# A change to a kernel

A Trainium2 kernel in raw Bass. Each change is traced through the code before it is run; then its result is given, and at the end why.

## The inputs

From the reference program:

~~~python
kernel_name = 'mk_adaln_d1_jaxref_r8_50d014'
~~~

The reference program's inputs, by name, type and shape:

~~~text
L0_attn_X: float32 [1, 1024, 256]
L0_attn_W_in: float32 [768, 256]
L0_attn_b_in: float32 [768]
L0_attn_W_out: float32 [256, 256]
L0_attn_b_out: float32 [256]
L0_ffn_w1: float32 [704, 256]
L0_ffn_w2: float32 [704, 256]
L0_ffn_w3: float32 [256, 704]
L0_c: float32 [1, 256]
L0_wmod: float32 [256, 1536]
~~~

## The kernel

This version passes the check below. Parts that the changes do not touch are left out, as marked.

~~~python
from contextlib import ExitStack
import numpy as np
import concourse.bass as bass
from concourse import mybir
F32 = mybir.dt.float32
F32R = mybir.dt.float32r
ALU = mybir.AluOpType
ACT = mybir.ActivationFunctionType
P = 128
S, D = 1024, 256
TILES = S // P
KC = D // P
ROT = D // 2
HALF = ROT // 2
HID = 704
FULL = HID // P
REST = HID - FULL * P
HC = FULL + 1
# ... lines 19 to 26 stand in the diff
MIN_GATE = 0.25
SA, CA, GA, SB, CB, GB = range(6)
def adaln_block(nc, x_in, w_in_t, b_in, b_q_cols, w_out_t, b_out_cols, w1_t, w2_t, w3_t, c_cols, wmod,
                cos_tok, sin_tok, cos_feat, sin_feat, ident_in, out):
    ctx = ExitStack()
    early = ExitStack()
    with ctx:
        def sb(name, shape, dt=F32):
            return ctx.enter_context(nc.sbuf_tensor(name, shape, dt))
        def early_sb(name, shape, dt=F32):
            return early.enter_context(nc.sbuf_tensor(name, shape, dt))
        def sem(name):
            return ctx.enter_context(nc.semaphore(name))
        x = sb("x", [P, TILES, D])
        w1 = sb("w1", [P, KC, HID])
        w2 = sb("w2", [P, KC, HID])
        w3 = sb("w3", [P, HC, D])
        c = sb("c", [P, KC])
        bq = sb("bq", [P, KC])
# ... lines 46 to 52 stand in the diff
        mod = sb("mod", [P, 6, KC])
        scale1 = sb("scale1", [P, KC])
# ... lines 55 to 62 left out
        meanvar = sb("meanvar", [P, 2, TILES, 2])
        var_eps = sb("var_eps", [P, 2, TILES])
        rstd = sb("rstd", [P, 2, TILES])
        xn = sb("xn", [P, TILES, D])
        x1 = sb("x1", [P, TILES, D])
# ... lines 68 to 78 stand in the diff
        w_hi = early_sb("w_hi", [P, KC, 3 * D], F32R)
        w_lo = early_sb("w_lo", [P, KC, 3 * D], F32R)
        w_out = early_sb("w_out", [P, KC, D])
        wm = early_sb("wm", [P, KC, 6 * D])
        cosk = early_sb("cosk", [P, TILES, HALF])
        sink = early_sb("sink", [P, TILES, 2, HALF])
        cosq = early_sb("cosq", [P, S])
        sinq = early_sb("sinq", [P, S])
        brow = early_sb("brow", [P, 2 * D])
        brow_r = early_sb("brow_r", [P, 2 * D], F32R)
# ... lines 89 to 93 left out
        kc = early_sb("kc", [P, 4, 2, HALF])
        ks = early_sb("ks", [P, 4, 2, HALF])
        kr = early_sb("kr", [P, 4, 2, HALF])
        kv = early_sb("kv", [P, TILES, D])
        kv_sum = early_sb("kv_sum", [P, 2, D])
        a = early_sb("a", [P, KC])
        wa = early_sb("wa", [P, KC, D])
# ... lines 101 to 115 stand in the diff
        turn_bank = [[bank[i] for i in (0, 1, 2, 3)], [bank[i] for i in (3, 0, 1, 0)]]
        up_bank = [(bank[4], bank[5]), (bank[6], bank[7]), (bank[2], bank[3])]
        down_bank = [bank[i] for i in (0, 1, 4, 5, 6, 7, 2, 3)]
        x_loaded = [sem(f"x_loaded{i}") for i in range(3)]
        c_loaded, ident_loaded, bcol_loaded, brow_loaded = (
            sem("c_loaded"), sem("ident_loaded"), sem("bcol_loaded"), sem("brow_loaded"))
        wm_a_loaded, wm_ga_loaded, wm_b_loaded = sem("wm_a_loaded"), sem("wm_ga_loaded"), sem("wm_b_loaded")
        w_kv_loaded, w_q_loaded, w_out_loaded = sem("w_kv_loaded"), sem("w_q_loaded"), sem("w_out_loaded")
# ... lines 124 to 131 stand in the diff
        gate_parts, gate_sized, gate_ready, shift_ready, rows_src_ready = (
            sem("gate_parts"), sem("gate_sized"), sem("gate_ready"), sem("shift_ready"), sem("rows_src_ready"))
        rows_spread, rows_ready = sem("rows_spread"), sem("rows_ready")
        stats_ready, aggr_ready, var_ready, rstd_ready = (
            sem("stats_ready"), sem("aggr_ready"), sem("var_ready"), sem("rstd_ready"))
        xn_ready, turned, hm_ready, hm_hi_ready, hm_lo_ready = (
            sem("xn_ready"), sem("turned"), sem("hm_ready"), sem("hm_hi_ready"), sem("hm_lo_ready"))
        w_hi_ready, w_lo_ready, brow_hi_ready, brow_lo_ready = (
            sem("w_hi_ready"), sem("w_lo_ready"), sem("brow_hi_ready"), sem("brow_lo_ready"))
        kv_done, kv_in_ready, squares_done = sem("kv_done"), sem("kv_in_ready"), sem("squares_done")
        rope_k_parts, rope_k_ready, kv_pass_ready, kv_rot_ready = (
            sem("rope_k_parts"), sem("rope_k_ready"), sem("kv_pass_ready"), sem("kv_rot_ready"))
        ssq_min_ready, rnorm_ready, kv_summed = sem("ssq_min_ready"), sem("rnorm_ready"), sem("kv_summed")
        a_summed, a_ready, wa_ready = sem("a_summed"), sem("a_ready"), sem("wa_ready")
        q_rot_done, q_pass_done, qc_ready, qs_ready, q_rot_ready, q_pass_ready = (
            sem("q_rot_done"), sem("q_pass_done"), sem("qc_ready"), sem("qs_ready"), sem("q_rot_ready"),
# ... lines 148 to 156 stand in the diff
        ORDER = [(h, j) for h in range(NH) for j in range(HC)]
        def cols(h):
# ... lines 159 to 164 stand in the diff
        @block.sync
        def _(sp):
            xv = x_in.rearrange("(p t) d -> p t d", t=TILES)
# ... lines 168 to 175 stand in the diff
            sp.dma_start(cosk[:, :, :], cos_tok.rearrange("(p t) d -> p t d", t=TILES)).then_inc(ropek_loaded[0], 16)
# ... lines 177 to 192 stand in the diff
                sp.wait_ge(out_ready, t1)
                sp.dma_start(ov[:, t0:t1, :], x[:, t0:t1, :]).then_inc(out_stored, 16)
            sp.wait_ge(out_stored, 16 * len(stores))
# ... lines 196 to 204 stand in the diff
                shift_c, scale_c = (SA, scale1) if layer == 0 else (SB, scale2)
                if layer == 1:
                    act.wait_ge(hm_lo_ready, PAIRS)
                for k in range(KC):
                    nc.scalar.activation(hm[:, k, pair_cols(i)], turn_bank[layer][i][:, k * 2 * P:(k + 1) * 2 * P],
                                         ACT.Identity, bias=mod[:, shift_c, k:k + 1], scale=scale_c[:, k:k + 1]
                                         ).then_inc(hm_ready, 1)
# ... lines 212 to 214 left out
            act.wait_ge(brow_loaded, 32)
            nc.scalar.activation(brow_r[:, :], brow[:, :], ACT.Identity).then_inc(brow_hi_ready, 1)
            def spread_rows(i, src, r):
# ... lines 218 to 232 stand in the diff
                act.wait_ge(kv_in_ready, t + 1)
                if t > 0:
                    act.wait_ge(squares_done, t)
                nc.scalar.activation(sq_junk[:, :], kv_in[:, t, 0:D], ACT.Square,
                                     accum_out=ssq[:, t:t + 1]).then_inc(squares_done, 1)
                if t in (2, 3):
                    modulate(0, t)
                if t == 4:
                    for r in range(2):
                        spread_rows(1, bank[6][:, r * D:(r + 1) * D], r)
                if t == 6:
# ... lines 244 to 254 stand in the diff
            modulate(1, 1)
            spread_rows(3, misc[:, GB_ROW:GB_ROW + D], 3)
            def hid_hi_part(n):
# ... lines 258 to 260 left out
                nc.scalar.activation(hid_hi[r, j, cols(h)], hid[r, n % 3, :], ACT.Identity).then_inc(hid_hi_ready, 1)
# ... lines 262 to 270 left out
                    modulate(1, n)
            hid_hi_part(len(ORDER) - 1)
# ... lines 273 to 279 stand in the diff
                for t in (2 * i, 2 * i + 1):
                    nc.vector.bn_stats(stats[:, layer, t, :], src[:, t, :]).then_inc(stats_ready, 1)
                for m, t in enumerate((2 * i, 2 * i + 1)):
                    dve.wait_ge(stats_ready, n + m + 1)
                    nc.vector.bn_aggr(meanvar[:, layer, t, :], stats[:, layer, t, :]).then_inc(aggr_ready, 1)
# ... lines 285 to 296 stand in the diff
                dve.wait_ge(hm_ready, KC * n)
                nc.vector.tensor_copy(hm_hi[:, :, cs], hm[:, :, cs]).then_inc(hm_hi_ready, 1)
                dve.wait_ge(hm_hi_ready, n)
                nc.vector.tensor_tensor(hm_lo[:, :, cs], hm[:, :, cs], hm_hi[:, :, cs].bitcast(F32), ALU.subtract
                                        ).then_inc(hm_lo_ready, 1)
            def w_hi_part(cs):
                nc.vector.tensor_copy(w_hi[:, :, cs], w_in[:, :, cs]).then_inc(w_hi_ready, 1)
# ... lines 304 to 307 left out
            def gate(n, v, r):
                g, s = mod[:, v, :], n
                nc.vector.tensor_scalar(gate_sign[:, s, :], g, 0.0, 2.0, ALU.is_ge, ALU.mult).then_inc(gate_parts, 1)
# ... lines 311 to 315 left out
                nc.vector.scalar_tensor_tensor(rows_src[:, r, :], gate_sign[:, s, :], -1.0, gate_size[:, s, :],
                                               ALU.add, ALU.mult).then_inc(gate_ready, 1)
            def misc_cols(v0, v1):
                return misc[:, MOD0 + v0 * KC:MOD0 + v1 * KC]
            dve.wait_ge(x_loaded[0], 16)
            norm_stats(0, 0)
            dve.wait_ge(sig_c_ready, 1)
# ... lines 323 to 330 stand in the diff
            nc.vector.tensor_scalar(scale1[:, :], misc_cols(CA, GA), 1.0, None, ALU.add).then_inc(mod_a_ready, 1)
            nc.vector.tensor_copy(mod[:, SA, :], misc_cols(SA, CA)).then_inc(mod_a_ready, 1)
            split_hm(0, 0)
            w_lo_part(1, slice(0, 2 * D))
            split_hm(0, 1)
            dve.wait_ge(brow_hi_ready, 1)
            nc.vector.tensor_tensor(brow_r[32:33, :], brow[32:33, :], brow_r[32:33, :].bitcast(F32), ALU.subtract
                                    ).then_inc(brow_lo_ready, 1)
# ... lines 339 to 346 stand in the diff
            dve.wait_ge(mod_a_ready, 2)
            nc.vector.tensor_tensor(shift[:, :], mod[:, SA, :], bo[:, :], ALU.add).then_inc(shift_ready, 1)
            dve.wait_ge(mod_ga_ready, 1)
            gate(0, GA, 2)
            dve.wait_ge(gate_ready, 1)
            dve.wait_ge(shift_ready, 1)
            nc.vector.tensor_tensor(rows_src[:, 0, :], rows_src[:, 2, :], scale1[:, :], ALU.mult
                                    ).then_inc(rows_src_ready, 1)
            nc.vector.tensor_tensor(rows_src[:, 1, :], rows_src[:, 2, :], shift[:, :], ALU.mult
                                    ).then_inc(rows_src_ready, 1)
            def threshold(i):
                dve.wait_ge(gamma_summed, i + 1)
# ... lines 359 to 372 stand in the diff
                if i == 0:
                    dve.wait_ge(ropek_loaded[0], 16)
                    dve.wait_ge(ropek_loaded[1], 16)
                if i >= 2:
                    dve.wait_ge(rope_k_ready, i - 1)
                kk = kv_in[:, ts, 0:ROT].rearrange("p t (a d) -> p t a d", a=2)
                nc.vector.tensor_tensor(kc[:, s, :, :], kk, cosk[:, ts, :].unsqueeze(2).to_broadcast([P, 2, 2, HALF]),
                                        ALU.mult).then_inc(rope_k_parts, 1)
                for e in range(2):
                    nc.vector.tensor_tensor(ks[:, s, e, :], kk[:, :, 1 - e, :], sink[:, ts, e, :], ALU.mult
                                            ).then_inc(rope_k_parts, 1)
                nc.vector.tensor_tensor(kv[:, ts, ROT:], kv_in[:, ts, ROT:D], kv_in[:, ts, D + ROT:], ALU.mult
                                        ).then_inc(kv_pass_ready, 1)
            def norm_guard(i):
                dve.wait_ge(squares_done, 2 * i + 2)
# ... lines 388 to 397 stand in the diff
                dve.wait_ge(kv_pass_ready, i + 1)
                dve.wait_ge(rnorm_ready, i + 1)
                for e in range(2):
                    t = 2 * i + e
                    if i == 0:
                        nc.vector.tensor_scalar(kv_sum[:, e, :], kv[:, t, :], rnorm[:, t:t + 1], None, ALU.mult
                                                ).then_inc(kv_summed, 1)
                    else:
                        dve.wait_ge(kv_summed, t - 1)
                        nc.vector.scalar_tensor_tensor(kv_sum[:, e, :], kv[:, t, :], rnorm[:, t:t + 1],
                                                       kv_sum[:, e, :], ALU.mult, ALU.add).then_inc(kv_summed, 1)
# ... lines 409 to 417 stand in the diff
                    split_hm(0, 3)
                    dve.wait_ge(w_q_loaded, 16)
                    w_hi_part(slice(2 * D, 3 * D))
# ... lines 421 to 431 stand in the diff
                                               ALU.add, ALU.mult).then_inc(qc_ready, 1)
            def q_sin(h):
                for a0, b0 in ((HALF, 0), (0, HALF)):
                    nc.vector.scalar_tensor_tensor(qs[b0:b0 + HALF, h, :], q_bank[h][0][a0:a0 + HALF, :],
                                                   bq[a0:a0 + HALF, 0:1], sinq[a0:a0 + HALF, cols(h)],
                                                   ALU.add, ALU.mult).then_inc(qs_ready, 1)
# ... lines 438 to 456 stand in the diff
                pair = x1[:, 2 * i:2 * i + 2, :].rearrange("p t d -> p (t d)")
                nc.vector.tensor_tensor(pair, y_bank[i][:, :], pair, ALU.add).then_inc(x1_ready, 1)
# ... lines 459 to 486 stand in the diff
                r = unit_rows(j)
                dve.wait_ge(sig_ready, n + 1)
                if n >= 3:
                    dve.wait_ge(hid_lo_ready, n - 2)
                    dve.wait_ge(hid_hi_ready, n - 2)
                src = second[:, :] if j < FULL else first[REST:P, :]
                nc.vector.tensor_tensor(hid[r, n % 3, :], src, sig[r, n % 3, :], ALU.mult).then_inc(hid_ready, 1)
            def hid_lo_part(n):
# ... lines 495 to 501 stand in the diff
                if n >= 1:
                    hid_lo_part(n - 1)
# ... lines 504 to 510 stand in the diff
                dve.wait_ge(down_done, t + 1)
                nc.vector.tensor_tensor(x[:, t, :], down_bank[t][:, 0:D], rows[:, 3, :], ALU.mult
                                        ).then_inc(ffn_scaled, 1)
                dve.wait_ge(ffn_scaled, t + 1)
                nc.vector.tensor_tensor(x[:, t, :], x[:, t, :], x1[:, t, :], ALU.add).then_inc(out_ready, 1)
        @block.gpsimd
        def _(pool):
# ... lines 518 to 536 stand in the diff
                    pool.wait_ge(rows_ready, 2)
                pool.wait_ge(xn_ready, 2 * i + 2)
                nc.gpsimd.tensor_tensor(x1[:, ts, :], xn[:, ts, :],
                                        rows[:, 0, :].unsqueeze(1).to_broadcast([P, 2, D]), ALU.mult
                                        ).then_inc(res_scaled, 1)
                pool.wait_ge(res_scaled, i + 1)
                nc.gpsimd.tensor_tensor(x1[:, ts, :], x1[:, ts, :], x[:, ts, :], ALU.add).then_inc(res_added, 1)
                pool.wait_ge(res_added, i + 1)
# ... lines 545 to 593 stand in the diff
                for m in range(v0 * KC, v1 * KC):
                    for k in range(KC):
                        last = nc.tensor.matmul(misc[:, MOD0 + m:MOD0 + m + 1], wm[:, k, m * P:(m + 1) * P],
                                                silu_c[:, k:k + 1], start=(k == 0), stop=(k == KC - 1))
                last.then_inc(mod_summed, 1)
            def turn(layer, i, first=False):
                if first:
                    pe.wait_ge(ident_loaded, 16)
                pe.wait_ge(xn_ready, layer * TILES + 2 * i + 2)
                for k in range(KC):
                    for e in range(2):
                        at = (k * 2 + e) * P
                        last = nc.tensor.transpose(turn_bank[layer][i][:, at:at + P],
                                                   xn[:, 2 * i + e, k * P:(k + 1) * P], ident[:, :])
                last.then_inc(turned, 1)
            def kv_tiles(*tiles):
                def term(t, x_part, w_part, first=False):
                    for k in range(KC):
                        nc.tensor.matmul(kv_bank[t][:, :], x_part[:, k, t * P:(t + 1) * P], w_part[:, k, 0:2 * D],
# ... lines 613 to 619 stand in the diff
                    pe.wait_ge(w_hi_ready, 1)
                    term(t, hm_hi, w_hi, first=True)
# ... lines 622 to 624 left out
                for t in tiles:
# ... lines 626 to 632 stand in the diff
                    last = nc.tensor.transpose(dst[:, k * P:(k + 1) * P],
                                               rows_src[:, r, k:k + 1].to_broadcast([P, P]), ident[:, :])
                return last
            def gamma(i):
# ... lines 637 to 647 stand in the diff
            mod_columns(SA, GA)
            turn(0, 1)
# ... lines 650 to 652 left out
            mod_columns(GA, SB)
# ... lines 654 to 663 stand in the diff
            spread(bank[3][:, 0:D], 2).then_inc(rows_spread, 1)
            kv_tiles(6)
            gamma(0)
            kv_tiles(7)
            def q_part(h, m, done):
                cs = slice(2 * D + m * P, 2 * D + (m + 1) * P)
                terms = [(w_hi, hm_hi), (w_hi, hm_lo), (w_lo, hm_hi)]
                for i, (w, t) in enumerate(terms):
                    if i == 2:
                        pe.wait_ge(w_lo_ready, 2)
                    for k in range(KC):
                        last = nc.tensor.matmul(q_bank[h][m][:, :], w[:, k, cs], t[:, k, cols(h)],
                                                start=(i == 0 and k == 0), stop=(i == 2 and k == KC - 1))
                last.then_inc(done, 1)
            pe.wait_ge(w_hi_ready, 2)
            q_part(0, 0, q_rot_done)
# ... lines 680 to 700 stand in the diff
                pe.wait_ge(q_pass_ready, i // 2 + 1)
                for e in range(2):
                    for k in range(KC):
                        t = 2 * i + e
                        last = nc.tensor.matmul(y_bank[i][:, e * D:(e + 1) * D], q[:, k, t * P:(t + 1) * P],
                                                wa[:, k, :], start=(k == 0), stop=(k == KC - 1))
                last.then_inc(y_done, 1)
            pe.wait_ge(wa_ready, KC)
# ... lines 709 to 725 stand in the diff
                    pe.wait_ge(hid_ready, n - 2)
# ... lines 727 to 735 stand in the diff
                for m in range(2 if j < FULL else 1):
                    for i, t in enumerate((hm_hi, hm_lo)):
                        for k in range(KC):
                            last = nc.tensor.matmul(up_bank[n % 3][m][:, :], w12q[:, k, c0[m]:c0[m] + P],
# ... lines 740 to 747 stand in the diff
            up(0)
            for n in range(1, len(ORDER)):
                if n == 2:
                    pe.wait_ge(x1_ready, 2)
                    turn(1, 2)
                if n == 3:
                    pe.wait_ge(hm_ready, KC * (PAIRS + 2))
                    turn(1, 3)
                if n == HC:
# ... lines 757 to 764 stand in the diff
                    pe.wait_ge(hid_ready, len(ORDER) - 2)
                if t == 4:
                    pe.wait_ge(hid_ready, len(ORDER) - 1)
                if t == 6:
# ... lines 769 to 778 stand in the diff
    freqs = np.arange(S, dtype=np.float32)[:, None] * inv_freq.astype(np.float32)[None, :]
# ... lines 780 to 816 left out
~~~

## The check

Each version is built for the chip and then run in the instruction-level simulator with its race detector on. The run must end, and the outputs must be finite and agree with the reference within bounds. A version can fail by a data race, a semaphore race, a deadlock, NaN or inf, wrong values, a read of memory that it has not written, or a refusal by the build. The simulator fills memory that was never written with NaN and refuses most reads of bytes that still belong to an earlier tile.

## Change 1, to the kernel above

~~~diff
--- before.py
+++ after.py
@@ -19,8 +19,7 @@
 NH = 2
 PAIRS = TILES // 2
 N = S // NH
-W12_FIRST = 2 * P
-WARM_UP = 40
+WARM_UP = 14
 EPS = 1e-5
 MIN_NORM = 1e-12
 QUANT_EPS = 1e-8
@@ -46,7 +45,7 @@
         bo = sb("bo", [P, KC])
         ident = sb("ident", [P, P])
         ones = sb("ones", [P, P])
-        ones_r = sb("ones_r", [P, P], F32R)
+        ones_r = sb("ones_r", [P, 2 * D], F32R)
         minus_half = sb("minus_half", [P, 2])
         sig_c = sb("sig_c", [P, KC])
         silu_c = sb("silu_c", [P, KC])
@@ -68,11 +67,10 @@
         hm = sb("hm", [P, KC, S])
         hm_hi = sb("hm_hi", [P, KC, S], F32R)
         hm_lo = sb("hm_lo", [P, KC, S], F32R)
-        abs_sum = sb("abs_sum", [P, 3])
+        abs_sum = sb("abs_sum", [P, 4])
         thr = sb("thr", [P, 3])
         nthr = sb("nthr", [P, 3])
-        below_a = sb("below_a", [P, P * KC * HC])
-        below_b = sb("below_b", [P, P * KC * HC])
+        below_a, below_b = sb("below_a", [P, HC * D]), sb("below_b", [P, HC * D])
         w12q = sb("w12q", [P, KC, 2 * HID], F32R)
         w3q = sb("w3q", [P, HC, D], F32R)
         w_in = early_sb("w_in", [P, KC, 3 * D])
@@ -101,15 +99,14 @@
         qc = early_sb("qc", [P, 2, N])
         qs = early_sb("qs", [P, 2, N])
         q = early_sb("q", [P, KC, S])
-        abs_junk = early_sb("abs_junk", [P, P * KC * HC])
         early.close()
         sig = sb("sig", [P, 3, N])
         hid = sb("hid", [P, 3, N])
         hid_hi = sb("hid_hi", [P, HC, S], F32R)
-        hid_lo = sb("hid_lo", [P, HC, S], F32R)
+        hid_lo = sb("hid_lo", [P, FULL, S], F32R)
         bank = [ctx.enter_context(nc.psum_tensor(f"bank{i}", [P, 512], F32)) for i in range(8)]
         misc = bank[7]
-        MOD0, A0, G0, GB_ROW = 0, 32, 48, D
+        MOD0, G0, GB_ROW = 0, 32, D
         kv_bank = [bank[(4, 5, 0, 1)[t % 4]] for t in range(TILES)]
         q_bank = [(bank[2], bank[3]), (bank[4], bank[5])]
         y_bank = [bank[0], bank[1], bank[6], bank[2]]
@@ -124,8 +121,7 @@
         ropek_loaded, ropeq_loaded = [sem("cosk_loaded"), sem("sink_loaded")], [sem("cosq_loaded"), sem("sinq_loaded")]
         ffn_loaded = [sem("w1_loaded"), sem("w2_loaded"), sem("w3_loaded")]
         out_stored = sem("out_stored")
-        brow_zeroed, w3_zeroed, exponent_set, ones_set, pads_zeroed = (
-            sem("brow_zeroed"), sem("w3_zeroed"), sem("exponent_set"), sem("ones_set"), sem("pads_zeroed"))
+        brow_zeroed, exponent_set, ones_set = sem("brow_zeroed"), sem("exponent_set"), sem("ones_set")
         sig_c_ready, silu_ready = sem("sig_c_ready"), sem("silu_ready")
         mod_summed, mod_a_ready, mod_ga_ready, mod_b_ready = (
             sem("mod_summed"), sem("mod_a_ready"), sem("mod_ga_ready"), sem("mod_b_ready"))
@@ -148,9 +144,10 @@
             sem("q_pass_ready"))
         res_scaled, res_added, res_ready, y_done, x1_ready = (
             sem("res_scaled"), sem("res_added"), sem("res_ready"), sem("y_done"), sem("x1_ready"))
-        abs_done, gamma_summed, thr_ready, below_ready = (
-            sem("abs_done"), sem("gamma_summed"), sem("thr_ready"), sem("below_ready"))
-        quant_ready = [sem("w1_quant_ready"), sem("w2_quant_ready"), sem("w3_quant_ready")]
+        abs_done, gamma_summed, thr_ready, sign_ready, below_ready, w3_below_ready = (
+            sem("abs_done"), sem("gamma_summed"), sem("thr_ready"), sem("sign_ready"), sem("below_ready"),
+            sem("w3_below_ready"))
+        quant_ready = sem("quant_ready")
         up_done, sig_ready, hid_ready, hid_hi_ready, hid_lo_ready = (
             sem("up_done"), sem("sig_ready"), sem("hid_ready"), sem("hid_hi_ready"), sem("hid_lo_ready"))
         down_done, ffn_scaled, out_ready = sem("down_done"), sem("ffn_scaled"), sem("out_ready")
@@ -159,6 +156,9 @@
             return slice(h * N, (h + 1) * N)
         def pair_cols(i):
             return slice(2 * i * P, 2 * (i + 1) * P)
+        def below(i):
+            buf, (_, k, n) = (below_a, below_b, below_a)[i], (w1, w2, w3)[i].shape
+            return buf[:, 0:k * n].rearrange("p (k n) -> p k n", n=n)
         def unit_rows(j):
             return slice(0, P if j < FULL else REST)
         block = ctx.enter_context(nc.Block())
@@ -168,8 +168,8 @@
             wv = w_in_t.rearrange("(k p) n -> p k n", p=P)
             wmv = wmod.rearrange("(k p) n -> p k n", p=P)
             sp.dma_start(x[:, 0:2, :], xv[:, 0:2, :]).then_inc(x_loaded[0], 16)
+            sp.dma_start(wm[:, :, 0:GA * D], wmv[:, :, 0:GA * D]).then_inc(wm_a_loaded, 16)
             sp.dma_start(x[:, 2:4, :], xv[:, 2:4, :]).then_inc(x_loaded[1], 16)
-            sp.dma_start(wm[:, :, 0:GA * D], wmv[:, :, 0:GA * D]).then_inc(wm_a_loaded, 16)
             sp.dma_start(w_in[:, :, 0:2 * D], wv[:, :, 0:2 * D]).then_inc(w_kv_loaded, 16)
             sp.dma_start(x[:, 4:8, :], xv[:, 4:8, :]).then_inc(x_loaded[2], 16)
             sp.dma_start(wm[:, :, GA * D:SB * D], wmv[:, :, GA * D:SB * D]).then_inc(wm_ga_loaded, 16)
@@ -177,16 +177,16 @@
             sp.dma_start(sink[:, :, :, :], sin_tok.rearrange("(p t) (a d) -> p t a d", t=TILES, a=2)
                          ).then_inc(ropek_loaded[1], 16)
             sp.dma_start(w1[:, :, :], w1_t.rearrange("(k p) n -> p k n", p=P)).then_inc(ffn_loaded[0], 16)
+            sp.dma_start(w_in[:, :, 2 * D:], wv[:, :, 2 * D:]).then_inc(w_q_loaded, 16)
             sp.dma_start(w2[:, :, :], w2_t.rearrange("(k p) n -> p k n", p=P)).then_inc(ffn_loaded[1], 16)
-            sp.dma_start(w_in[:, :, 2 * D:], wv[:, :, 2 * D:]).then_inc(w_q_loaded, 16)
             sp.dma_start(cosq[:, :], cos_feat).then_inc(ropeq_loaded[0], 16)
             sp.dma_start(sinq[:, :], sin_feat).then_inc(ropeq_loaded[1], 16)
             sp.dma_start(w_out[:, :, :], w_out_t.rearrange("(k p) n -> p k n", p=P)).then_inc(w_out_loaded, 16)
             sp.dma_start(wm[:, :, SB * D:], wmv[:, :, SB * D:]).then_inc(wm_b_loaded, 16)
-            sp.wait_ge(w3_zeroed, 1)
             sp.dma_start(w3[:, 0:FULL, :], w3_t[0:FULL * P, :].rearrange("(k p) n -> p k n", p=P)
                          ).then_inc(ffn_loaded[2], 16)
-            sp.dma_start(w3[0:REST, FULL, :], w3_t[FULL * P:, :]).then_inc(ffn_loaded[2], 16)
+            for r in (0, REST):
+                sp.dma_start(w3[r:r + REST, FULL, :], w3_t[FULL * P:, :]).then_inc(ffn_loaded[2], 16)
             ov = out.rearrange("(p t) d -> p t d", t=TILES)
             stores = [(0, 2), (2, 4), (4, 6), (6, 7), (7, 8)]
             for t0, t1 in stores:
@@ -196,9 +196,15 @@
         @block.scalar
         def _(act):
             act.dma_start(c[:, :], c_cols).then_inc(c_loaded, 16)
+            act.dma_start(ident[:, :], ident_in).then_inc(ident_loaded, 16)
             nc.scalar.preload_act_table(ACT.Sigmoid)
             act.wait_ge(c_loaded, 16)
             nc.scalar.activation(sig_c[:, :], c[:, :], ACT.Sigmoid).then_inc(sig_c_ready, 1)
+            act.wait_ge(brow_zeroed, 1)
+            for r in (0, 32):
+                act.dma_start(brow[r:r + 1, :], b_in[:, 0:2 * D]).then_inc(brow_loaded, 16)
+            act.dma_start(bq[:, :], b_q_cols).then_inc(bcol_loaded, 16)
+            act.dma_start(bo[:, :], b_out_cols).then_inc(bcol_loaded, 16)
             def modulate(layer, i):
                 n = layer * PAIRS + i
                 act.wait_ge(turned, n + 1)
@@ -218,15 +224,22 @@
                 act.wait_ge(rows_spread, i)
                 nc.scalar.activation(rows[:, r, :], src, ACT.Identity).then_inc(rows_ready, 1)
             def abs_sums(i):
-                act.wait_ge(ffn_loaded[i], 32 if i == 2 else 16)
-                if i == 2:
-                    act.wait_ge(w3_zeroed, 1)
-                if i > 0:
-                    act.wait_ge(abs_done, i)
-                w = (w1, w2, w3)[i]
-                n = w.shape[1] * w.shape[2]
-                nc.scalar.activation(abs_junk[:, 0:n], w[:, :, :].rearrange("p k n -> p (k n)"), ACT.Abs,
-                                     accum_out=abs_sum[:, i:i + 1]).then_inc(abs_done, 1)
+                act.wait_ge(ffn_loaded[i], 48 if i == 2 else 16)
+                if i < 2:
+                    parts = [(slice(0, P), slice(0, KC))]
+                else:
+                    act.wait_ge(quant_ready, 1)
+                    parts = [(slice(0, P), slice(0, FULL)), (slice(0, REST), slice(FULL, HC))]
+                for m, (rows_, chunks) in enumerate(parts):
+                    nc.scalar.activation(below(i)[rows_, chunks, :], (w1, w2, w3)[i][rows_, chunks, :], ACT.Abs,
+                                         accum_out=abs_sum[rows_, i + m:i + m + 1]).then_inc(abs_done, 1)
+            def flags_below(i):
+                act.wait_ge(thr_ready, 2 * i + 2)
+                act.wait_ge(abs_done, i + 1)
+                nc.scalar.activation(below(i), (w1, w2)[i][:, :, :], ACT.Sign, bias=nthr[:, i:i + 1], scale=-1.0
+                                     ).then_inc(sign_ready, 1)
+                act.wait_ge(sign_ready, i + 1)
+                nc.scalar.activation(below(i), below(i), ACT.Relu).then_inc(below_ready, 1)
             for t in range(TILES):
                 act.wait_ge(kv_done, t + 1)
                 nc.scalar.activation(kv_in[:, t, :], kv_bank[t][:, :], ACT.Identity).then_inc(kv_in_ready, 1)
@@ -244,11 +257,15 @@
                     spread_rows(2, bank[3][:, 0:D], 2)
                 if t in (3, 5):
                     abs_sums(t // 2 - 1)
-            for h in range(NH):
+            def q_pass(h):
                 act.wait_ge(q_pass_done, h + 1)
                 act.wait_ge(bcol_loaded, 32)
                 nc.scalar.activation(q[:, 1, cols(h)], q_bank[h][1][:, :], ACT.Identity, bias=bq[:, 1:2]
                                      ).then_inc(q_pass_ready, 1)
+            flags_below(0)
+            q_pass(0)
+            flags_below(1)
+            q_pass(1)
             abs_sums(2)
             act.wait_ge(mod_b_ready, 2)
             modulate(1, 0)
@@ -273,7 +290,6 @@
         @block.vector
         def _(dve):
             nc.vector.memset(brow[:, :], 0.0).then_inc(brow_zeroed, 1)
-            nc.vector.memset(w3[REST:P, FULL, :], 0.0).then_inc(w3_zeroed, 1)
             def norm_stats(layer, i):
                 src = (x, x1)[layer]
                 n = layer * TILES + 2 * i
@@ -285,12 +301,6 @@
                 dve.wait_ge(aggr_ready, n + 2)
                 nc.vector.tensor_scalar(var_eps[:, layer, 2 * i:2 * i + 2], meanvar[:, layer, 2 * i:2 * i + 2, 1],
                                         EPS, None, ALU.add).then_inc(var_ready, 1)
-            def norm_apply(layer, i):
-                src = (x, x1)[layer]
-                dve.wait_ge(rstd_ready, layer * PAIRS + i + 1)
-                for t in (2 * i, 2 * i + 1):
-                    nc.vector.tensor_scalar(xn[:, t, :], src[:, t, :], meanvar[:, layer, t, 0:1],
-                                            rstd[:, layer, t:t + 1], ALU.subtract, ALU.mult).then_inc(xn_ready, 1)
             def split_hm(layer, i):
                 n = layer * PAIRS + i + 1
                 cs = pair_cols(i)
@@ -323,8 +333,6 @@
             nc.vector.tensor_tensor(silu_c[:, :], c[:, :], sig_c[:, :], ALU.mult).then_inc(silu_ready, 1)
             dve.wait_ge(x_loaded[1], 16)
             norm_stats(0, 1)
-            norm_apply(0, 0)
-            norm_apply(0, 1)
             dve.wait_ge(w_kv_loaded, 16)
             w_hi_part(slice(0, 2 * D))
             dve.wait_ge(mod_summed, 1)
@@ -339,8 +347,6 @@
             dve.wait_ge(x_loaded[2], 16)
             norm_stats(0, 2)
             norm_stats(0, 3)
-            norm_apply(0, 2)
-            norm_apply(0, 3)
             dve.wait_ge(mod_summed, 2)
             nc.vector.tensor_copy(mod[:, GA, :], misc_cols(GA, SB)).then_inc(mod_ga_ready, 1)
             dve.wait_ge(bcol_loaded, 32)
@@ -359,14 +365,16 @@
                 for dst, sign in ((thr, 1), (nthr, -1)):
                     nc.vector.tensor_scalar(dst[:, i:i + 1], misc[:, G0 + i:G0 + i + 1], sign * 0.5 / (HID * D),
                                             sign * 0.5 * QUANT_EPS, ALU.mult, ALU.add).then_inc(thr_ready, 1)
-            def quantise(i, c0, c1):
+            def quantise(i):
                 w = (w1, w2, w3)[i]
-                dst = w3q[:, :, c0:c1] if i == 2 else w12q[:, :, i * HID + c0:i * HID + c1]
-                flags = (below_a, below_b, below_a)[i][:, 0:w.shape[1] * w.shape[2]].rearrange("p (k n) -> p k n", n=w.shape[2])
+                dst = w3q[:, :, :] if i == 2 else w12q[:, :, i * HID:(i + 1) * HID]
                 dve.wait_ge(thr_ready, 2 * i + 2)
-                dve.wait_ge(below_ready, i + 1)
-                nc.vector.scalar_tensor_tensor(dst, w[:, :, c0:c1], thr[:, i:i + 1], flags[:, :, c0:c1],
-                                               ALU.is_gt, ALU.subtract).then_inc(quant_ready[i], 1)
+                if i < 2:
+                    dve.wait_ge(below_ready, i + 1)
+                else:
+                    dve.wait_ge(w3_below_ready, 1)
+                nc.vector.scalar_tensor_tensor(dst, w[:, :, :], thr[:, i:i + 1], below(i),
+                                               ALU.is_gt, ALU.subtract).then_inc(quant_ready, 1)
             def rope_k(i):
                 ts, s = slice(2 * i, 2 * i + 2), slice(2 * i % 4, 2 * i % 4 + 2)
                 dve.wait_ge(kv_in_ready, 2 * i + 2)
@@ -388,10 +396,14 @@
                 nc.vector.tensor_scalar(ssq_min[:, 2 * i:2 * i + 2], ssq[:, 2 * i:2 * i + 2], MIN_NORM * MIN_NORM,
                                         None, ALU.max).then_inc(ssq_min_ready, 1)
             def times_v(i):
-                s = 2 * i % 4
+                s = slice(2 * i % 4, 2 * i % 4 + 2)
+                dve.wait_ge(rope_k_parts, 3 * (i + 1))
+                if i >= 2:
+                    dve.wait_ge(kv_rot_ready, i - 1)
+                nc.vector.tensor_tensor(kr[:, s, :, :], kc[:, s, :, :], ks[:, s, :, :], ALU.add).then_inc(rope_k_ready, 1)
                 dve.wait_ge(rope_k_ready, i + 1)
                 nc.vector.tensor_tensor(kv[:, 2 * i:2 * i + 2, 0:ROT],
-                                        kr[:, s:s + 2, :, :].rearrange("p t a d -> p t (a d)"),
+                                        kr[:, s, :, :].rearrange("p t a d -> p t (a d)"),
                                         kv_in[:, 2 * i:2 * i + 2, D:D + ROT], ALU.mult).then_inc(kv_rot_ready, 1)
             def sum_kv(i):
                 dve.wait_ge(kv_rot_ready, i + 1)
@@ -409,9 +421,7 @@
             for i in range(PAIRS):
                 rope_k(i)
                 norm_guard(i)
-                if i > 0:
-                    times_v(i - 1)
-                    sum_kv(i - 1)
+                times_v(i)
                 if i == 0:
                     split_hm(0, 2)
                 if i == 1:
@@ -421,11 +431,9 @@
                     w_lo_part(2, slice(2 * D, 3 * D))
                 if i == 2:
                     threshold(0)
-            last = PAIRS - 1
-            s = slice(2 * last % 4, 2 * last % 4 + 2)
-            dve.wait_ge(rope_k_parts, 3 * PAIRS)
-            nc.vector.tensor_tensor(kr[:, s, :, :], kc[:, s, :, :], ks[:, s, :, :], ALU.add).then_inc(rope_k_ready, 1)
-            times_v(last)
+                if i < PAIRS - 1:
+                    sum_kv(i)
+            threshold(1)
             def q_cos(h):
                 dve.wait_ge(q_rot_done, h + 1)
                 nc.vector.scalar_tensor_tensor(qc[:, h, :], q_bank[h][0][:, :], bq[:, 0:1], cosq[:, cols(h)],
@@ -438,19 +446,20 @@
             for r in ropeq_loaded:
                 dve.wait_ge(r, 16)
             q_cos(0)
-            sum_kv(last)
+            sum_kv(PAIRS - 1)
             q_sin(0)
-            threshold(1)
+            q_cos(1)
+            q_sin(1)
+            quantise(0)
             dve.wait_ge(a_summed, 1)
-            nc.vector.tensor_copy(a[:, :], misc[:, A0:A0 + KC]).then_inc(a_ready, 1)
+            nc.vector.tensor_copy(a[:, :], bank[6][:, 0:KC]).then_inc(a_ready, 1)
             dve.wait_ge(a_ready, 1)
             dve.wait_ge(w_out_loaded, 16)
             dve.wait_ge(rows_ready, 3)
             for k in range(KC):
                 nc.vector.scalar_tensor_tensor(wa[:, k, :], w_out[:, k, :], a[:, k:k + 1], rows[:, 2, :],
                                                ALU.mult, ALU.mult).then_inc(wa_ready, 1)
-            q_cos(1)
-            q_sin(1)
+            quantise(1)
             def add_y(i):
                 dve.wait_ge(y_done, i + 1)
                 dve.wait_ge(res_ready, i + 1)
@@ -459,28 +468,20 @@
                 dve.wait_ge(x1_ready, i + 1)
             add_y(0)
             norm_stats(1, 0)
-            norm_apply(1, 0)
-            quantise(0, 0, W12_FIRST)
             add_y(1)
             norm_stats(1, 1)
             dve.wait_ge(mod_summed, 3)
             nc.vector.tensor_copy(mod[:, SB:, :].rearrange("p v k -> p (v k)"), misc_cols(SB, 6)
                                   ).then_inc(mod_b_ready, 1)
             nc.vector.tensor_scalar(scale2[:, :], misc_cols(CB, GB), 1.0, None, ALU.add).then_inc(mod_b_ready, 1)
-            norm_apply(1, 1)
             dve.wait_ge(mod_b_ready, 2)
             gate(1, GB, 3)
-            threshold(2)
             split_hm(1, 0)
             split_hm(1, 1)
-            quantise(1, 0, REST + W12_FIRST)
-            quantise(0, W12_FIRST, HID)
-            quantise(1, REST + W12_FIRST, HID)
+            threshold(2)
             for i in (2, 3):
                 add_y(i)
                 norm_stats(1, i)
-            for i in (2, 3):
-                norm_apply(1, i)
             def product(n):
                 h, j = ORDER[n]
                 first, second = up_bank[n % 3]
@@ -495,7 +496,8 @@
                 h, j = ORDER[n]
                 r = unit_rows(j)
                 dve.wait_ge(hid_hi_ready, n + 1)
-                nc.vector.tensor_tensor(hid_lo[r, j, cols(h)], hid[r, n % 3, :], hid_hi[r, j, cols(h)].bitcast(F32),
+                lo = hid_lo[:, j, cols(h)] if j < FULL else hid_hi[REST:P, FULL, cols(h)]
+                nc.vector.tensor_tensor(lo, hid[r, n % 3, :], hid_hi[r, j, cols(h)].bitcast(F32),
                                         ALU.subtract).then_inc(hid_lo_ready, 1)
             for n in range(len(ORDER)):
                 product(n)
@@ -504,7 +506,7 @@
                 if n in (2, 3):
                     split_hm(1, n)
                 if n == 6:
-                    quantise(2, 0, D)
+                    quantise(2)
             hid_lo_part(len(ORDER) - 1)
             dve.wait_ge(rows_ready, 4)
             for t in range(TILES):
@@ -518,19 +520,20 @@
             nc.gpsimd.memset(minus_half[:, :], -0.5).then_inc(exponent_set, 1)
             nc.gpsimd.memset(ones[:, :], 1.0).then_inc(ones_set, 1)
             nc.gpsimd.memset(ones_r[:, :].bitcast(F32), 1.0).then_inc(ones_set, 1)
-            pool.dma_start(ident[:, :], ident_in).then_inc(ident_loaded, 16)
-            pool.wait_ge(brow_zeroed, 1)
-            for r in (0, 32):
-                pool.dma_start(brow[r:r + 1, :], b_in[:, 0:2 * D]).then_inc(brow_loaded, 16)
-            pool.dma_start(bq[:, :], b_q_cols).then_inc(bcol_loaded, 16)
-            pool.dma_start(bo[:, :], b_out_cols).then_inc(bcol_loaded, 16)
             def inv_std(layer, i):
                 pool.wait_ge(var_ready, layer * PAIRS + i + 1)
                 nc.gpsimd.tensor_tensor(rstd[:, layer, 2 * i:2 * i + 2], var_eps[:, layer, 2 * i:2 * i + 2],
                                         minus_half[:, :], ALU.pow).then_inc(rstd_ready, 1)
+            def norm_apply(layer, i):
+                src = (x, x1)[layer]
+                pool.wait_ge(rstd_ready, layer * PAIRS + i + 1)
+                for t in (2 * i, 2 * i + 1):
+                    nc.gpsimd.tensor_scalar(xn[:, t, :], src[:, t, :], meanvar[:, layer, t, 0:1],
+                                            rstd[:, layer, t:t + 1], ALU.subtract, ALU.mult).then_inc(xn_ready, 1)
             pool.wait_ge(exponent_set, 1)
             for i in range(PAIRS):
                 inv_std(0, i)
+                norm_apply(0, i)
             def residual(i):
                 ts = slice(2 * i, 2 * i + 2)
                 if i == 0:
@@ -545,49 +548,30 @@
                 nc.gpsimd.tensor_tensor(x1[:, ts, :], x1[:, ts, :],
                                         rows[:, 1, :].unsqueeze(1).to_broadcast([P, 2, D]), ALU.add
                                         ).then_inc(res_ready, 1)
-            def rope_k_sum(i):
-                s = 2 * i % 4
-                pool.wait_ge(rope_k_parts, 3 * (i + 1))
-                if i >= 2:
-                    pool.wait_ge(kv_rot_ready, i - 1)
-                nc.gpsimd.tensor_tensor(kr[:, s:s + 2, :, :], kc[:, s:s + 2, :, :], ks[:, s:s + 2, :, :], ALU.add
-                                        ).then_inc(rope_k_ready, 1)
             def inv_norm(i):
                 pool.wait_ge(ssq_min_ready, i + 1)
                 nc.gpsimd.tensor_tensor(rnorm[:, 2 * i:2 * i + 2], ssq_min[:, 2 * i:2 * i + 2],
                                         minus_half[:, :], ALU.pow).then_inc(rnorm_ready, 1)
-            def flags_below(i):
-                w = (w1, w2, w3)[i]
-                pool.wait_ge(thr_ready, 2 * i + 2)
-                if i == 2:
-                    pool.wait_ge(quant_ready[i - 2], 2)
-                nc.gpsimd.tensor_scalar((below_a, below_b, below_a)[i][:, 0:w.shape[1] * w.shape[2]].rearrange("p (k n) -> p k n", n=w.shape[2]),
-                                        w[:, :, :], nthr[:, i:i + 1], None, ALU.is_lt).then_inc(below_ready, 1)
             def q_sum(h):
                 pool.wait_ge(qc_ready, h + 1)
                 pool.wait_ge(qs_ready, 2 * (h + 1))
                 nc.gpsimd.tensor_tensor(q[:, 0, cols(h)], qc[:, h, :], qs[:, h, :], ALU.add).then_inc(q_rot_ready, 1)
-            for i in range(PAIRS - 1):
-                rope_k_sum(i)
+            for i in range(PAIRS):
                 inv_norm(i)
                 if i < 2:
                     residual(i)
-            inv_norm(PAIRS - 1)
-            flags_below(0)
             q_sum(0)
-            flags_below(1)
-            inv_std(1, 0)
             q_sum(1)
-            inv_std(1, 1)
             residual(2)
-            residual(3)
-            inv_std(1, 2)
-            inv_std(1, 3)
-            flags_below(2)
-            pool.wait_ge(x1_ready, PAIRS)
-            pool.wait_ge(below_ready, 3)
-            for buf in (hid_hi, hid_lo):
-                nc.gpsimd.memset(buf[REST:P, FULL, :].bitcast(F32), 0.0).then_inc(pads_zeroed, 1)
+            for i in range(PAIRS):
+                inv_std(1, i)
+                norm_apply(1, i)
+                if i == 1:
+                    residual(3)
+            pool.wait_ge(thr_ready, 6)
+            pool.wait_ge(abs_done, 4)
+            nc.gpsimd.tensor_scalar(below(2), w3[:, :, :], nthr[:, 2:3], None, ALU.is_lt
+                                    ).then_inc(w3_below_ready, 1)
         @block.tensor
         def _(pe):
             def mod_columns(v0, v1):
@@ -613,7 +597,7 @@
                                          start=(first and k == 0), stop=False)
                 for t in tiles:
                     if t in (2, 3):
-                        pe.wait_ge(hm_ready, KC * t)
+                        pe.wait_ge(hm_ready, KC * (t - 1))
                     if t >= 4:
                         pe.wait_ge(kv_in_ready, t - 3)
                     pe.wait_ge(hm_hi_ready, t // 2 + 1)
@@ -626,7 +610,7 @@
                     pe.wait_ge(w_lo_ready, 1)
                     term(t, hm_hi, w_lo)
                     pe.wait_ge(brow_lo_ready, 1)
-                    nc.tensor.matmul(kv_bank[t][:, :], ones_r[:, :], brow_r[:, :], start=False, stop=True
+                    nc.tensor.matmul(kv_bank[t][:, :], ones_r[:, 0:P], brow_r[:, :], start=False, stop=True
                                      ).then_inc(kv_done, 1)
             def spread(dst, r):
                 for k in range(KC):
@@ -637,11 +621,17 @@
                 pe.wait_ge(abs_done, i + 1)
                 if i > 0:
                     pe.wait_ge(thr_ready, 2 * i)
-                nc.tensor.matmul(misc[:, G0 + i:G0 + i + 1], ones[:, :], abs_sum[:, i:i + 1],
-                                 start=True, stop=True).then_inc(gamma_summed, 1)
+                g = misc[:, G0 + i:G0 + i + 1]
+                if i < 2:
+                    nc.tensor.matmul(g, ones[:, :], abs_sum[:, i:i + 1], start=True, stop=True).then_inc(gamma_summed, 1)
+                else:
+                    pe.wait_ge(abs_done, 4)
+                    nc.tensor.matmul(g, ones[:, :], abs_sum[:, 2:3], start=True, stop=False)
+                    nc.tensor.matmul(g, ones[0:REST, :], abs_sum[0:REST, 3:4], start=False, stop=True
+                                     ).then_inc(gamma_summed, 1)
             pe.wait_ge(ones_set, 2)
             for _ in range(WARM_UP):
-                nc.tensor.matmul(bank[6][:, 0:P], ones_r[:, :], ones_r[:, :], start=True, stop=True)
+                nc.tensor.matmul(bank[6][:, :], ones_r[:, 0:P], ones_r[:, :], start=True, stop=True)
             turn(0, 0, first=True)
             pe.wait_ge(silu_ready, 1)
             pe.wait_ge(wm_a_loaded, 16)
@@ -654,10 +644,10 @@
             kv_tiles(2)
             turn(0, 2)
             kv_tiles(3)
-            turn(0, 3)
             pe.wait_ge(rows_src_ready, 2)
             spread(bank[6][:, 0:D], 0)
             spread(bank[6][:, D:2 * D], 1).then_inc(rows_spread, 1)
+            turn(0, 3)
             kv_tiles(4)
             kv_tiles(5)
             pe.wait_ge(hm_ready, KC * PAIRS)
@@ -680,21 +670,19 @@
             pe.wait_ge(rows_ready, 3)
             q_part(0, 1, q_pass_done)
             pe.wait_ge(kv_in_ready, 6)
+            gamma(1)
             q_part(1, 0, q_rot_done)
-            gamma(1)
             q_part(1, 1, q_pass_done)
             pe.wait_ge(kv_summed, TILES)
-            pe.wait_ge(thr_ready, 4)
+            pe.wait_ge(rows_ready, 2)
             for m in range(KC):
                 for e in range(2):
-                    last = nc.tensor.matmul(misc[:, A0 + m:A0 + m + 1], kv_sum[:, e, m * P:(m + 1) * P], ones[:, 0:1],
+                    last = nc.tensor.matmul(bank[6][:, m:m + 1], kv_sum[:, e, m * P:(m + 1) * P], ones[:, 0:1],
                                             start=(e == 0), stop=(e == 1))
             last.then_inc(a_summed, 1)
             def y_pair(i):
                 if i < 2:
                     pe.wait_ge(kv_in_ready, TILES)
-                if i == 2:
-                    pe.wait_ge(rows_ready, 2)
                 if i == 3:
                     pe.wait_ge(qs_ready, 2)
                 pe.wait_ge(q_rot_ready, i // 2 + 1)
@@ -709,17 +697,16 @@
             y_pair(0)
             y_pair(1)
             pe.wait_ge(wm_b_loaded, 16)
+            pe.wait_ge(thr_ready, 4)
             mod_columns(SB, 6)
+            turn(1, 0)
             y_pair(2)
-            pe.wait_ge(mod_b_ready, 2)
-            gamma(2)
-            y_pair(3)
-            turn(1, 0)
             pe.wait_ge(x1_ready, 1)
             turn(1, 1)
             pe.wait_ge(gate_ready, 2)
-            pe.wait_ge(thr_ready, 6)
             spread(misc[:, GB_ROW:GB_ROW + D], 3).then_inc(rows_spread, 1)
+            gamma(2)
+            y_pair(3)
             def up(n):
                 h, j = ORDER[n]
                 if n >= 3:
@@ -727,9 +714,8 @@
                 if n == 1:
                     pe.wait_ge(rows_ready, 4)
                     pe.wait_ge(x1_ready, 3)
+                    pe.wait_ge(thr_ready, 6)
                 if n == 2:
-                    pe.wait_ge(quant_ready[0], 2)
-                    pe.wait_ge(quant_ready[1], 2)
                     pe.wait_ge(x1_ready, 4)
                     pe.wait_ge(hm_ready, KC * (PAIRS + 1))
                 c0 = (j * P, (FULL + 1 + j) * P)
@@ -740,8 +726,7 @@
                                                     t[:, k, cols(h)], start=(i == 0 and k == 0),
                                                     stop=(i == 1 and k == KC - 1))
                 last.then_inc(up_done, 1)
-            pe.wait_ge(quant_ready[0], 1)
-            pe.wait_ge(quant_ready[1], 1)
+            pe.wait_ge(quant_ready, 2)
             pe.wait_ge(hm_hi_ready, PAIRS + 2)
             pe.wait_ge(hm_lo_ready, PAIRS + 2)
             pe.wait_ge(qs_ready, 4)
@@ -757,8 +742,7 @@
                     pe.wait_ge(hm_hi_ready, 2 * PAIRS)
                     pe.wait_ge(hm_lo_ready, 2 * PAIRS)
                 up(n)
-            pe.wait_ge(quant_ready[2], 1)
-            pe.wait_ge(pads_zeroed, 2)
+            pe.wait_ge(quant_ready, 3)
             pe.wait_ge(hm_ready, KC * 2 * PAIRS)
             for t in range(TILES):
                 if t == 2:
@@ -769,10 +753,15 @@
                     pe.wait_ge(hid_ready, len(ORDER))
                 for j in range(HC):
                     n = HC * (t // (TILES // NH)) + j + 1
-                    for u, ready in ((hid_hi, hid_hi_ready), (hid_lo, hid_lo_ready)):
-                        pe.wait_ge(ready, n)
-                        last = nc.tensor.matmul(down_bank[t][:, 0:D], u[:, j, t * P:(t + 1) * P], w3q[:, j, :],
-                                                start=(j == 0 and u is hid_hi), stop=(j == HC - 1 and u is hid_lo))
+                    pe.wait_ge(hid_hi_ready, n)
+                    if j == FULL:
+                        pe.wait_ge(hid_lo_ready, n)
+                    last = nc.tensor.matmul(down_bank[t][:, 0:D], hid_hi[:, j, t * P:(t + 1) * P], w3q[:, j, :],
+                                            start=(j == 0), stop=(j == FULL))
+                    if j < FULL:
+                        pe.wait_ge(hid_lo_ready, n)
+                        nc.tensor.matmul(down_bank[t][:, 0:D], hid_lo[:, j, t * P:(t + 1) * P], w3q[:, j, :],
+                                         start=False, stop=False)
                 last.then_inc(down_done, 1)
 def rope_tables():
     inv_freq = (np.float32(1.0) / np.float32(10000.0) ** (np.arange(0, ROT, 2, dtype=np.float32) / np.float32(ROT)))
~~~

### Trace

1. Hunks, in order.
- Constants: `WARM_UP` 14, `W12_FIRST` gone.
- Buffers: `ones_r` [128,512], `abs_sum` 4 columns, `below_a/b` 1536 elements; `abs_junk` and `A0` gone; `hid_lo` has FULL=5 chunks.
- Semaphores: `w3_zeroed` and `pads_zeroed` gone; `sign_ready` and `w3_below_ready` new; one `quant_ready`.
- SP: DMAs reordered, w3's tail loaded twice (partitions 0 and 64). ACT: takes Pool's small DMAs; `abs_sums` into `below`, new `flags_below`, `q_pass` interleaved.
- DVE: `norm_apply` leaves, the kr sum enters `times_v`, quantise in whole matrices, `hid_lo_part` writes `hid_hi[64:128, 5]`.
- Pool: `norm_apply` enters, w3 flags last, the pad memsets gone.
- PE: kv wait changed, gamma(2) in two matmuls, `a` in bank 6, spread/gamma(2)/turn order changed, down loop regrouped.

2. Is w3 complete? HID=704, FULL=5, REST=64. `for r in (0, REST)` fills partitions 0:64 and 64:128 of chunk 5 from rows 640:704. Three DMAs give 48, and `abs_sums(2)` waits 48. Pool and DVE read w3 after `abs_done` 4 or thresholds derived from it. Closed.

3. Is the sum of |w3| right, with the tail doubled? Parts are all partitions of chunks 0:5 into column 2, and 0:64 of chunk 5 into column 3. gamma(2) uses `ones[0:REST]` with `abs_sum[0:REST, 3:4]`, so column 3's unwritten rows stay unread. The second matmul has start=False and adds to the first. `abs_done` reaches 1+1+2=4, waited.

4. Flags by ACT: Sign(-w + nthr) is 1 only for w < nthr, and Relu removes -1; equality gives 0, as `is_lt` does. Relu waits on `sign_ready`. Sizes: w1 and w2 1408, w3 1536. `below_a` is reused by `abs_sums(2)` after `quant_ready` 1, which follows quantise(0)'s read. Pool rewrites it after `abs_done` 4. Closed.

5. Down projection. For j=5 the DVE inputs are `hid[0:64]` and `hid_hi[0:64]`, in one quadrant; the output is `hid_hi[64:128, 5]`. The weight's upper half repeats w3's tail, so one 128-row matmul yields hi+lo. PE waits for `hid_hi_ready` and `hid_lo_ready` n before it. j=0 hi starts and j=5 stops; `hid_lo` is indexed only 0..4. No pad remains unwritten.

6. Early buffers under the late ones: sig covers w_in, hid covers w_hi, and hid_hi begins over w_lo, w_out and wm. up(0) waits on `hm_lo_ready` 6, and `mod_columns` and the q parts precede it on PE, whose matmuls complete in order. Writers of sig and hid follow `up_done`. Closed.

7. First half on PE. kv tile 2 reuses bank 0 after `hm_ready` KC*(2-1)=2, exactly modulate(0,0); tile 3 reuses bank 1 after 4, exactly modulate(0,1). turn(0,3) still precedes kv_tiles(4), and modulate(0,3) runs at ACT t=3, so `hm_ready` 8 arrives. Warm-up writes 512 columns, one bank.

8. Deadlock? DVE threshold(1) needs gamma(1), which follows q_part(0,1) and needs `abs_done` 2 from ACT t=5. ACT flags_below(0) needs threshold(0), in DVE's i=2. q_pass(0), then flags_below(1), needs threshold(1). quantise(0) needs `below_ready` 1 and releases `abs_sums(2)`. quantise(1) needs `below_ready` 2. No cycle.

9. Second half. PE turn(1,0) needs Pool's norm_apply(1,0), fed by add_y(0) and y_pair(0). turn(1,1) likewise needs add_y(1). gamma(2) releases threshold(2), after which DVE does add_y(2) and add_y(3); y_pair(3) follows gamma(2). Pool's residual(3) comes before inv_std(1,2). All advance.

10. Pool norm_apply: rstd is waited on; x and meanvar are behind `var_ready`. Layer 1's overwrite of xn follows residual's reads and, by the y chain, PE's first turns. kr in `times_v` waits on 3*(i+1) parts and on `rope_k_ready` before its read. Closed.

11. Bank 6: `a` now goes to `bank[6][:, 0:KC]` after `rows_ready` 2, so ACT's reads are over. y_pair(2) writes bank 6 after `wa_ready`, which follows DVE's copy. turn(1,0) in bank 3 follows q_pass(0) through y_pair(0). Closed.

12. Bank 7 (`misc`). mod_columns(SB,6) waits `thr_ready` 4; the spread waits `gate_ready` 2, and gate(1) follows `mod_b_ready` 2. So the earlier reads are over. The new tail is `spread(misc[:, GB_ROW:...], 3).then_inc(rows_spread, 1)`, then `gamma(2)`. ACT reads with `spread_rows(3, misc[:, GB_ROW:GB_ROW + D], 3)` once `rows_spread` is 3. What orders gamma(2)'s write of misc column 34 against that read of columns 256:512? gamma waits `abs_done` 3 and 4 and `thr_ready` 4, all from before modulate(1,1). None follows `rows_ready` 4. The first `rows_ready` 4 wait on PE is in up(1), after gamma(2).

13. Do disjoint columns close it? The Trainium skill's PSUM page says that engines must be kept apart by bank and quadrant, not by address; a TensorE write with a ScalarE read at disjoint columns of one bank collides. Both accesses cover all partitions of bank 7. The old code ran gamma(2) first, and its spread waited `thr_ready` 6.

14. A second pair: threshold(2) on DVE reads column 34, needing only `gamma_summed` 3. split_hm(1,1) before it needs `hm_ready` 12, which ACT gives before spread_rows(3). So a DVE read and an ACT read of bank 7 are unordered as well; the same page counts reads against reads. up(1)'s `thr_ready` 6 and `rows_ready` 4 guard only the later matmul.

15. Would they meet in time? PE issues gamma(2) right after the spread, while ACT is probably still in modulate(1,1), so actual overlap is unlikely. A detector that needs overlapping bytes or overlapping time would stay silent. The earlier waits on `mod_b_ready` before gamma(2) and on `thr_ready` before the spread guarded only disjoint columns of bank 7, which points to bank-level ordering being required.

16. Weighing: arithmetic, counts, coverage and progress all close. The one open place is bank 7: gamma(2)'s write against ACT's spread_rows(3) read, then the DVE/ACT read pair. The forecast is a PSUM bank conflict, with a pass quite possible if disjoint columns are tolerated.

Verdict before the run: it fails with a data race (chance of passing: 46 in 100).

### Result

The version failed with a data race.

~~~text
PsumBankConflict: PSUM bank conflict (core 0): Activation READ(bank7) and the earlier PE WRITE(bank7) both use PSUM bank 7, partitions 0-31, and nothing orders them: the earlier instruction is PE instruction #169 and engine Activation is only synchronized with PE instructions through #168.
Prior Instruction I-968 :  PE Matmult wait:S[abs_done]>=4 out=[dt.float32@bank7_set+34:[[512, 128], [1, 1]]] in=[dt.float32@abs_sum_set+2:[[4, 128], [1, 1]], dt.float32@ones_set:[[128, 128], [1, 128]]] start_tensor_calc=True stop_tensor_calc=False tile_size=(128, 128) tile_position=(0, 0) 
Current Instruction I-187 : ACT Activation wait:S[rows_spread]>=3 out=[dt.float32@rows_set+768:[[1024, 128], [1, 256]]] in=[dt.float32@bank7_set+256:[[512, 128], [1, 256]], 0, 1, 0] func=ActivationFunctionType.Identity  update:S[rows_ready]++1
~~~

## Trying a fix

Step 12 found it: PE #169 is the first matmul of `gamma(2)`, writing bank 7 column 34 against I-187, ACT's `spread_rows(3, ...)` read. A repair must put `rows_ready` 4 before `gamma(2)`; this also orders the `threshold(2)` read of step 14.

~~~diff
--- before.py
+++ after.py
@@ -706,4 +706,5 @@
             pe.wait_ge(gate_ready, 2)
             spread(misc[:, GB_ROW:GB_ROW + D], 3).then_inc(rows_spread, 1)
+            pe.wait_ge(rows_ready, 4)
             gamma(2)
             y_pair(3)
~~~

The fourth `rows_ready` increment comes when ACT has finished reading bank 7, so both matmuls of `gamma(2)` and, through `gamma_summed`, the read in `threshold(2)` follow it. The new risk is a deadlock, but `turn(1, 1)` and the third `rows_spread` increment precede the wait on PE, and ACT needs nothing from `gamma(2)` to get there. A fault in the feed-forward part, which the first run never reached, remains possible. Chance of passing: 83 in 100.

The patched version passed the check.

The run confirms that the wait closes the reported pair without a deadlock; the patched version was not run on a chip. The patch cures the fault and gives up running `gamma(2)` and `y_pair(3)` beside ACT's read. Another place is `gamma(2)` ahead of the spread, with `thr_ready` 6 awaited between them. So "A repair must put `rows_ready` 4 before `gamma(2)`" was too strict.

The forecast's "A fault in the feed-forward part, which the first run never reached" is too wide: `quantise(0)` and `quantise(1)` precede `add_y(0)` on DVE, and so had run before ACT reached `spread_rows(3, ...)`.

## Why change 1 failed

Two engines on one PSUM bank and quadrant must be ordered even at disjoint columns. The rule comes from the Trainium skill's PSUM page, and the check enforces it.

Before the change, `gamma(2)` came first and the spread waited for `thr_ready` 6, so PE's write and DVE's read were both over.

A run on a chip can be harmed if the accesses overlap: the page reports `PSUM_COLLISION`, status 1004 and mostly wrong data for colliding reads.

The trace in hindsight. The forecast was right. Step 12 decided it, by finding that no wait of `gamma(2)` follows ACT's read, and step 13 supplied the bank-by-quadrant rule. Step 15 rested on a guess about timing, "ACT is probably still in modulate(1,1)"; the message shows only that the write came earlier and that nothing orders the read after it. The result settles step 15's doubt about the checker: it reports disjoint columns for want of ordering. Step 5's "in one quadrant" holds only of where the two DVE inputs start, which is what counts there; their 64 partitions span two quadrants. The second pair in step 14, DVE against ACT, is not named by the message and was not run alone. The patched version does not have it, since `threshold(2)` follows `gamma(2)`, which now waits for `rows_ready` 4.

To carry over. When an access to PSUM by TensorE, ScalarE or VectorE is moved past a wait or an increment that ordered it against another of these engines, check that some wait still orders every pair that shares a bank and quadrant, two reads included, even where the columns are disjoint.
